# Five-layer graph network with edge features, then mixture-of-experts node head

A Trainium2 kernel in raw Bass, and a series of changes to it. Each change is traced through the code, then its result is given.

The first block sorts 53125 edges by destination tile into 232 groups of 256 slots, scatters slot records to DRAM, normalizes the node rows `h`, and transposes edge attributes into `attr_t`. The second block loops over L = 5 layers: each group passes through an edge MLP on the tensor engine, gathers node rows with an accumulating DMA, applies a ReLU, and is summed by matmul and then added into `agg`. After the groups, each layer runs a node MLP with two batch normalizations and adds the result to `h`. The third block normalizes `h` again and evaluates shared and routed experts. Named semaphores order the engines, and the `Link` helper orders dependent vector instructions by one increment and one wait each.

## The inputs

The reference program's inputs, by name, type and shape:

~~~text
x: float32 [3125, 256]
src: int32 [53125]
dst: int32 [53125]
edge_attr_16: float32 [53125, 16]
L0_gnn_ee_w1: float32 [5, 16, 256]
L0_gnn_ee_b1: float32 [5, 256]
L0_gnn_ee_w2: float32 [5, 256, 256]
L0_gnn_ee_b2: float32 [5, 256]
L0_gnn_eps: float32 [5]
L0_gnn_mlp_w1: float32 [5, 256, 512]
L0_gnn_mlp_b1: float32 [5, 512]
L0_gnn_bn1_g: float32 [5, 512]
L0_gnn_bn1_b: float32 [5, 512]
L0_gnn_mlp_w2: float32 [5, 512, 256]
L0_gnn_mlp_b2: float32 [5, 256]
L0_gnn_bn_g: float32 [5, 256]
L0_gnn_bn_b: float32 [5, 256]
L0_ffn_sW1: float32 [256, 256]
L0_ffn_sb1: float32 [256]
L0_ffn_sW2: float32 [256, 128]
L0_ffn_sb2: float32 [128]
L0_ffn_sW3: float32 [128, 256]
L0_ffn_sb3: float32 [256]
L0_ffn_eW1: float32 [4, 256, 128]
L0_ffn_eb1: float32 [4, 128]
L0_ffn_eW2: float32 [4, 128, 64]
L0_ffn_eb2: float32 [4, 64]
L0_ffn_eW3: float32 [4, 64, 256]
L0_ffn_eb3: float32 [4, 256]
L0_ffn_gW: float32 [256, 4]
L0_ffn_gb: float32 [4]
~~~

## The kernel

This version passes the check below. Parts that the changes do not touch are left out, as marked.

~~~python
import concourse.bass as bass
from concourse import mybir
from contextlib import ExitStack
F32 = mybir.dt.float32
F32R = mybir.dt.float32r
I32 = mybir.dt.int32
ALU = mybir.AluOpType
ACT = mybir.ActivationFunctionType
AX = mybir.AxisListType.X
ds = bass.ds
N, D, DE, L, E = 3125, 256, 16, 5, 53125
D2 = 2 * D
TP = 125
NT = N // TP
EC = E // TP
GS = 256
NG = (E + NT * (GS - 1)) // GS
SLOTS = NG * GS
UN = 8
NIT = NG // UN
assert NG % UN == 0 and N == NT * TP and E == EC * TP
RW = 2 + DE
SRC, DLOC, ATT = 0, 1, 2
EPS = 1e-5
BIG = 3.0e38
CH = [(t, min(4, NT - t)) for t in range(0, NT, 4)]
NCH = len(CH)
SB = 17
NSB = EC // SB
assert EC == SB * NSB
FILL = 58
NFILL = SLOTS // (128 * FILL)
assert SLOTS == NFILL * 128 * FILL
PK = 4
NPK = NG // PK
# ... lines 36 to 39 left out
    def __init__(self, eng, sem, base=0):
        self.eng, self.sem, self.base, self.n = eng, sem, base, 0
    def __call__(self, ins):
        self.n += 1
        ins.then_inc(self.sem, 1)
        self.eng.wait_ge(self.sem, self.base + self.n)
def gnn_moe_kernel(nc, x, src, dst, edge_attr, ee_w1, ee_b1, ee_w2, ee_b2, eps, mlp_w1, mlp_b1,
# ... lines 47 to 49 left out
    with ctx:
        def sb(name, shape, dt=F32):
            return ctx.enter_context(nc.sbuf_tensor(name, shape, dt))
        def sem(name):
            return ctx.enter_context(nc.semaphore(name))
        rec = nc.dram_tensor("slot_records", [SLOTS, RW], F32, kind="Internal").ap()
        attr_t = nc.dram_tensor("attributes_t", [4 * DE, SLOTS], F32, kind="Internal").ap()
        table = nc.dram_tensor("node_table", [N, D], F32, kind="Internal").ap()
# ... lines 58 to 103 left out
        KA = 4 * DE + 2
# ... lines 105 to 128 left out
        st_ln = sb("st_ln", [128, NT, 6])
        r_a, r_b, r_y, r_t, r_s, r_o = (sb(f"r{k}", [128, NT]) for k in range(6))
        sW1_s = sb("sW1_s", [128, 2, SH1])
        sW2_s = sb("sW2_s", [128, 2, SH2])
        sW3_s = sb("sW3_s", [128, D])
        eW1_s = sb("eW1_s", [128, NE, 2, EH1])
        eW2_s = sb("eW2_s", [128, NE, 2 * EH2])
        eW3_s = sb("eW3_s", [128, 2, D])
        gW_s = sb("gW_s", [128, 2, NE])
        gb_s = sb("gb_s", [128, NE])
        sb1_s = sb("sb1_s", [128, 2])
        sb2_s = sb("sb2_s", [128, 1])
        eb1_s = sb("eb1_s", [128, NE])
        eb2_s = sb("eb2_s", [128, 2])
        b_out = sb("b_out", [1 + NE, D])
        lg = sb("lg", [128, NT, NE])
        pr = sb("pr", [128, NT, NE])
        rk = sb("rk", [128, NE, NT])
        cmp = sb("cmp", [128, NT])
        w5 = sb("w5", [128, NT, 1 + NE])
        sel = sb("sel", [1 + NE, 2, 128])
        wT = sb("wT", [1 + NE, 2, 500])
        ps = ctx.enter_context(nc.psum_tensor("ps", [128, 8, 512], F32))
        edges_in, x_in, vec_in, moe_in = sem("edges_in"), sem("x_in"), sem("vec_in"), sem("moe_in")
        consts, pool_own = sem("consts"), sem("pool_own")
        zeros_made, filled = sem("zeros_made"), sem("filled")
        counts_made, sums_made, slots_made = sem("counts_made"), sem("sums_made"), sem("slots_made")
        pool_pace, dve_pace = sem("pool_pace"), sem("dve_pace")
        staged = sem("staged")
        scattered = [sem(f"scattered{b}") for b in range(2)]
        d_pre, d_lay, d_moe = sem("d_pre"), sem("d_lay"), sem("d_moe")
        att_loaded = [sem(f"att_loaded{b}") for b in range(2)]
        att_high, att_low, att_tr, att_ev = sem("att_high"), sem("att_low"), sem("att_tr"), sem("att_ev")
        att_out = [sem(f"att_out{b}") for b in range(2)]
        sqrt_ask, sqrt_done = sem("sqrt_ask"), sem("sqrt_done")
        h_rows, tab_made, tab_out = sem("h_rows"), sem("tab_made"), sem("tab_out")
        w_in, w_high, w_ready = sem("w_in"), sem("w_high"), sem("w_ready")
        m_in = sem("m_in")
        at_in = [sem(f"at_in{b}") for b in range(UN)]
        meta_in = [sem(f"meta_in{b}") for b in range(UN)]
        gathered = [sem(f"gathered{b}") for b in range(4)]
        mm1, mm2, mm3 = sem("mm1"), sem("mm2"), sem("mm3")
        hid_high, hid_low, e_out = sem("hid_high"), sem("hid_low"), sem("e_out")
        msg_high, msg_low, picked, added = sem("msg_high"), sem("msg_low"), sem("picked"), sem("added")
        z_tr, z_ev0, z_ev1 = sem("z_tr"), sem("z_ev0"), sem("z_ev1")
        u_mm, u_ev, bn1_ready = sem("u_mm"), sem("u_ev"), sem("bn1_ready")
        v_made, z2_mm, z2_ev, bn2_ready = sem("v_made"), sem("z2_mm"), sem("z2_ev"), sem("bn2_ready")
        zn_made, zn_tr = sem("zn_made"), sem("zn_tr")
        xr_in, y_made, y_tr, y_ev0, y_ev1 = sem("xr_in"), sem("y_made"), sem("y_tr"), sem("y_ev0"), sem("y_ev1")
        lg_mm, lg_ev, ex_ask, ex_done, w_made = (sem("lg_mm"), sem("lg_ev"), sem("ex_ask"),
                                                 sem("ex_done"), sem("w_made"))
        a_mm, a_ev, d_mm, d_ev = sem("a_mm"), sem("a_ev"), sem("d_mm"), sem("d_ev")
        out_made, out_done = sem("out_made"), sem("out_done")
        def rsqrt(link, dve, var, rows, n, asked):
            a, b, y, t = (r[0:rows, 0:n] for r in (r_a, r_b, r_y, r_t))
            link(nc.vector.tensor_scalar(a, var, EPS, None, ALU.add))
            nc.vector.reciprocal(b, a).then_inc(sqrt_ask, 1)
            dve.wait_ge(sqrt_done, asked)
            link(nc.vector.tensor_tensor(t, y, y, ALU.mult))
            link(nc.vector.tensor_tensor(t, t, a, ALU.mult))
            link(nc.vector.tensor_scalar(t, t, -0.5, 1.5, ALU.mult, ALU.add))
            link(nc.vector.tensor_tensor(y, y, t, ALU.mult))
            return y
        def sqrt_for(act, rows, n, asked):
            act.wait_ge(sqrt_ask, asked)
            nc.scalar.activation(r_y[0:rows, 0:n], r_b[0:rows, 0:n], ACT.Sqrt).then_inc(sqrt_done, 1)
        def layer_norm(link, dve, a, o, asked, made):
            for t in range(NT):
                nc.vector.bn_stats(st_ln[0:TP, t, :], a[0:TP, t, :]).then_inc(link.sem, 1)
            link.n += NT
            dve.wait_ge(link.sem, link.base + link.n)
            for t in range(NT):
                nc.vector.bn_aggr(mv[0:TP, t, :], st_ln[0:TP, t, :]).then_inc(link.sem, 1)
            link.n += NT
            dve.wait_ge(link.sem, link.base + link.n)
            y = rsqrt(link, dve, mv[0:TP, :, 1], TP, NT, asked)
            for t in range(NT):
                nc.vector.tensor_scalar(o[0:TP, t, :], a[0:TP, t, :], mv[0:TP, t, 0:1], y[0:TP, t:t + 1],
                                        ALU.subtract, ALU.mult).then_inc(made, 1)
        ctx.enter_context(nc.allow_non_contiguous_dma(reason="small vectors and slot records"))
        with nc.Block() as block:
            @block.sync
            def _(sp):
# ... lines 212 to 244 left out
                def load_att(it, b):
                    sp.dma_start(att_in[:, b, :, :].rearrange("p (k j) w -> p k (j w)", k=PK),
                                 rec[ds(it * PK * GS, PK * GS), :]
                                 .rearrange("(k p j) w -> p k (j w)", k=PK, p=128)).then_inc(att_loaded[b], 16)
                def store_att(it, b):
                    sp.wait_ge(att_ev, it + 1)
                    for half in range(2):
                        sp.dma_start(attr_t[half * 2 * DE:(half + 1) * 2 * DE, ds(it * PK * GS, PK * GS)],
                                     att_t[:, b, :]).then_inc(att_out[b], 16)
# ... lines 254 to 267 left out
            def _(pool):
                gp = nc.gpsimd
                gp.memset(ident[:, :], 0.0).then_inc(pool_own, 1)
                gp.memset(lower[:, :], 1.0).then_inc(pool_own, 1)
                gp.memset(ones[:, :], 1.0).then_inc(pool_own, 1)
                gp.memset(sel[:, :, :], 0.0).then_inc(pool_own, 1)
                pool.wait_ge(pool_own, 4)
                gp.affine_select(out=ident[:, :], in_=ident[:, :], compare_op=ALU.not_equal, fill=1.0,
                                 base=0, pattern=[[-1, 128]], channel_multiplier=1).then_inc(consts, 1)
                gp.affine_select(out=lower[:, :], in_=lower[:, :], compare_op=ALU.is_gt, fill=0.0,
                                 base=0, pattern=[[1, 128]], channel_multiplier=-1).then_inc(consts, 1)
                gp.affine_select(out=sel[:, :, :].rearrange("p q (r c) -> p q r c", r=2),
                                 in_=sel[:, :, :].rearrange("p q (r c) -> p q r c", r=2),
                                 compare_op=ALU.not_equal, fill=1.0, base=1,
                                 pattern=[[2, 2], [1, 2], [0, EH2]], channel_multiplier=-1).then_inc(consts, 1)
                gp.iota(iota_n[:, :], pattern=[[1, TP]], base=0, channel_multiplier=0,
                        allow_small_or_imprecise_dtypes=True).then_inc(consts, 1)
                gp.iota(part_id[:, :], pattern=[[0, 1]], base=0, channel_multiplier=1,
                        allow_small_or_imprecise_dtypes=True).then_inc(consts, 1)
                gp.iota(g_iota[:, :], pattern=[[1, NG]], base=0, channel_multiplier=0,
                        allow_small_or_imprecise_dtypes=True).then_inc(consts, 1)
                pool.wait_ge(filled, 16 * NFILL)
                def scatter(k, b):
                    pool.wait_ge(staged, 4 * (k + 1))
                    pool.sem_inc(pool_pace)
                    for c in range(SB):
                        gp.indirect_dma_start(rec, bass.IndirectOffsetOnAxis(ap=stage_ix[0:TP, b, c:c + 1], axis=0),
                                              stage[0:TP, b, c, :], None).then_inc(scattered[b], 16)
                with pool.Fori(0, NSB // 2) as i:
                    scatter(2 * i, 0)
                    scatter(2 * i + 1, 1)
                scatter(NSB - 1, 0)
            @block.scalar
            def _(act):
                act.wait_ge(zeros_made, 2)
                fill = rec.rearrange("(c p r) w -> c p r w", c=NFILL, p=128)
                for c in range(NFILL):
                    act.dma_start(fill[c], clear[:, :, :]).then_inc(filled, 16)
                act.wait_ge(edges_in, 48)
                act.wait_ge(slots_made, 1)
                def stage_block(k, b):
                    cols = ds(k * SB, SB)
                    o = stage[0:TP, b, :, :]
                    nc.scalar.copy(o[:, :, ATT:RW], attr_raw[:, cols, :]).then_inc(staged, 1)
                    nc.scalar.copy(o[:, :, DLOC], dloc[:, cols]).then_inc(staged, 1)
                    nc.scalar.copy(o[:, :, SRC].bitcast(I32), src_i[:, cols]).then_inc(staged, 1)
                    nc.scalar.copy(stage_ix[0:TP, b, :], slot_i[:, cols]).then_inc(staged, 1)
                stage_block(0, 0)
                stage_block(1, 1)
                with act.Fori(1, NSB // 2) as i:
                    for b in range(2):
                        act.wait_ge(scattered[b], i * 16 * SB)
                        stage_block(2 * i + b, b)
                act.wait_ge(scattered[0], NSB // 2 * 16 * SB)
                stage_block(NSB - 1, 0)
                sqrt_for(act, TP, NT, 1)
                def high_part(it, b, turn, first):
                    act.wait_ge(att_loaded[b], turn * 16)
                    if not first:
                        act.wait_ge(att_tr, it - 1)
                    nc.scalar.copy(att_hl[:, b, :, 0:DE].bitcast(F32R), att_in[:, b, :, ATT:RW]).then_inc(att_high, 1)
                def evacuate(it, b, turn, first):
                    act.wait_ge(att_tr, it + 1)
                    if not first:
                        act.wait_ge(att_out[b], (turn - 1) * 32)
                    nc.scalar.copy(att_t[:, b, :], ps[0:2 * DE, 2 * b:2 * b + 2, :]
                                   .rearrange("p a c -> p (a c)")).then_inc(att_ev, 1)
                for b in range(2):
                    high_part(b, b, 1, True)
                    evacuate(b, b, 1, True)
                with act.Fori(1, NPK // 2) as i:
                    for b in range(2):
                        high_part(2 * i + b, b, i + 1, False)
                        evacuate(2 * i + b, b, i + 1, False)
            @block.vector
            def _(dve):
                vc = nc.vector
                link = Link(dve, d_pre)
                link(vc.memset(clear[:, :, :], 0.0))
                vc.memset(clear[:, :, DLOC], -1.0).then_inc(zeros_made, 1)
                vc.memset(eW2_s[:, :, :], 0.0).then_inc(zeros_made, 1)
                vc.memset(at[4 * DE:KA, :, :].bitcast(F32), 1.0).then_inc(d_pre, 1)
                vc.memset(ones_c, 1.0).then_inc(d_pre, 1)
                vc.memset(bucket, 0.0).then_inc(d_pre, 1)
                vc.memset(counts[:, :], 0.0).then_inc(d_pre, 1)
                link.n += 4
                dve.wait_ge(d_pre, link.n)
                dve.wait_ge(edges_in, 48)
                link(vc.tensor_copy(dst_f, dst_i))
                for b in range(1, NT):
                    link(vc.scalar_tensor_tensor(out=bucket, in0=dst_f, scalar=float(b * TP), in1=bucket,
                                                 op0=ALU.is_ge, op1=ALU.add))
                link(vc.scalar_tensor_tensor(out=dloc, in0=bucket, scalar=-float(TP), in1=dst_f,
                                             op0=ALU.mult, op1=ALU.add))
                link(vc.memset(rank, 0.0))
                for b in range(NT):
                    link(vc.tensor_scalar(mask, bucket, float(b), None, ALU.is_equal))
                    link(vc.tensor_tensor_scan(prefix, ones_c, mask, 0.0, ALU.mult, ALU.add))
                    link(vc.tensor_copy(counts[0:TP, b:b + 1], prefix[:, EC - 1:EC]))
                    link(vc.tensor_tensor(part, mask, prefix, ALU.mult))
                    last = vc.tensor_tensor(rank, rank, part, ALU.add)
                    if b < NT - 1:
                        link(last)
                last.then_inc(counts_made, 1)
                dve.wait_ge(sums_made, 1)
                link(vc.tensor_scalar(cnt_i[:, :], ps[:, 1, 0:NT], float(GS - 1), None, ALU.add))
                link(vc.tensor_scalar(cnt_i[:, :], cnt_i[:, :], GS.bit_length() - 1, None,
                                      ALU.logical_shift_right))
                link(vc.tensor_copy(groups[:, :], cnt_i[:, :]))
                link(vc.tensor_tensor_scan(groups_end[:, :], ones[:, 0:NT], groups[:, :], 0.0,
                                           ALU.mult, ALU.add))
                link(vc.tensor_tensor(offset[:, :], groups_end[:, :], groups[:, :], ALU.subtract))
                link(vc.tensor_scalar(offset[:, :], offset[:, :], float(GS), -1.0, ALU.mult, ALU.add))
                link(vc.tensor_tensor(offset[:, :], offset[:, :], ps[:, 0, 0:NT], ALU.add))
                for b in range(NT):
                    link(vc.tensor_scalar(part, bucket, float(b), offset[0:TP, b:b + 1], ALU.is_equal, ALU.mult))
                    link(vc.tensor_tensor(rank, rank, part, ALU.add))
                vc.tensor_copy(slot_i, rank).then_inc(slots_made, 1)
                link(vc.memset(gt_f[:, :], 0.0))
                for b in range(NT - 1):
                    link(vc.scalar_tensor_tensor(out=gt_f[:, :], in0=g_iota[:, :], scalar=groups_end[0:1, b:b + 1],
                                                 in1=gt_f[:, :], op0=ALU.is_ge, op1=ALU.add))
                link(vc.tensor_copy(group_tile[:, :], gt_f[:, :]))
                link(vc.tensor_scalar(w1_low[:, :], part_id[:, :], float(4 * DE), None, ALU.is_equal))
                link(vc.tensor_scalar(w1_high[:, :], part_id[:, :], float(2 * DE), None, ALU.is_lt))
                link(vc.tensor_tensor(w1_high[:, :], w1_high[:, :], w1_low[:, :], ALU.add))
                link(vc.tensor_scalar(w1_low[:, :], w1_high[:, :], -1.0, 1.0, ALU.mult, ALU.add))
                dve.wait_ge(vec_in, 16 * (6 * L + 1))
                link(vc.tensor_scalar(vec_all[:, :, V_EPS], vec_all[:, :, V_EPS], 1.0, None, ALU.add))
                link(vc.memset(vec_all[:, :, V_FLOOR], 0.0))
                link(vc.memset(vec_all[:, L - 1:L, V_FLOOR], -BIG))
                dve.wait_ge(x_in, 16)
                layer_norm(link, dve, h, h, 1, h_rows)
                def low_part(it, b):
                    dve.wait_ge(att_high, it + 1)
                    vc.tensor_tensor(att_hl[:, b, :, DE:2 * DE], att_in[:, b, :, ATT:RW], att_hl[:, b, :, 0:DE],
                                     ALU.subtract).then_inc(att_low, 1)
                with dve.Fori(0, NPK // 2) as i:
                    for b in range(2):
                        low_part(2 * i + b, b)
            @block.tensor
            def _(pe):
                pe.wait_ge(counts_made, 1)
                pe.wait_ge(consts, 6)
                nc.tensor.matmul(ps[:, 0, 0:NT], lower[:, :], counts[:, :], start=True, stop=True)
                nc.tensor.matmul(ps[:, 1, 0:NT], ones[:, :], counts[:, :], start=True, stop=True)\
                    .then_inc(sums_made, 1)
                pe.wait_ge(slots_made, 1)
                def transposes(it, b, first):
                    pe.wait_ge(att_low, it + 1)
                    if not first:
                        pe.wait_ge(att_ev, it - 1)
                    for q in range(2 * PK):
                        c = q * 128
                        last = nc.tensor.transpose(ps[0:2 * DE, 2 * b + c // 512, c % 512:c % 512 + 128],
                                                   att_hl[:, b, q, :], ident[:, :])
                    last.then_inc(att_tr, 1)
                for b in range(2):
                    transposes(b, b, True)
                with pe.Fori(1, NPK // 2) as i:
                    for b in range(2):
                        transposes(2 * i + b, b, False)
        def groups_loop(eng, step):
            for b in range(UN):
                step(b, 0, b)
            with eng.Fori(1, NIT - 1) as i:
                for b in range(UN):
                    step(i * UN + b, i, b)
            for b in range(UN):
                step((NIT - 1) * UN + b, NIT - 1, b)
        def is_past(g, k):
            return not isinstance(g, int) or g >= k
        def has(g, k):
            return not isinstance(g, int) or g + k < NG
        LAG, LAG_A = 4, 5
        GATHER_LAG = 3
        with nc.Block() as block:
            @block.sync
            def _(sp):
                with sp.Fori(0, L) as l:
                    sp.wait_ge(h_rows, (l + 1) * NT)
                    for k in range(4):
                        sp.dma_start(w1_raw[k * DE:(k + 1) * DE, :],
                                     ee_w1[ds(l, 1), :, :].rearrange("a k d -> (a k) d")).then_inc(w_in, 16)
                    for k in range(2):
                        sp.dma_start(w1_raw[4 * DE + k:4 * DE + k + 1, :], ee_b1[ds(l, 1), :]).then_inc(w_in, 16)
                    sp.dma_start(w2_raw[:, :, :], ee_w2[ds(l, 1), :, :].rearrange("a (k p) d -> p (a k) d", p=128))\
                        .then_inc(w_in, 16)
                    sp.dma_start(b2_all[:, :], ee_b2[ds(l, 1), :].to_broadcast([128, D])).then_inc(w_in, 16)
                    def attributes(g, i, b):
                        if is_past(g, UN):
                            sp.wait_ge(mm1, l * NG + g - (UN - 1))
                        sp.dma_start(at[0:4 * DE, b, :].bitcast(F32), attr_t[:, ds(g * GS, GS)]).then_inc(at_in[b], 16)
                    def slots(g, i, b):
                        if is_past(g, UN):
                            sp.wait_ge(picked, l * NG + g - (UN - 1))
                            sp.wait_ge(msg_high, l * NG + g - (UN - 1))
                        sp.dma_start(meta[:, b, :, :].bitcast(F32), rec[ds(g * GS, GS), 0:ATT]
                                     .rearrange("(p j) w -> p j w", j=2)).then_inc(meta_in[b], 16)
                    for b in range(UN):
                        attributes(b, 0, b)
                        slots(b, 0, b)
                    for k in range(2):
                        sp.dma_start(m1[:, k, :], mlp_w1[ds(l, 1), k * 128:(k + 1) * 128, :]
                                     .rearrange("a p f -> (a p) f")).then_inc(m_in, 16)
                    for k in range(4):
                        sp.dma_start(m2[:, k, :], mlp_w2[ds(l, 1), k * 128:(k + 1) * 128, :]
                                     .rearrange("a p f -> (a p) f")).then_inc(m_in, 16)
                    with sp.Fori(1, NIT) as i:
                        for b in range(UN):
                            attributes(i * UN + b, i, b)
                            slots(i * UN + b, i, b)
            @block.gpsimd
            def _(pool):
                with pool.Fori(0, L) as l:
                    pool.wait_ge(tab_out, (l + 1) * 16)
                    pool.sem_inc(pool_pace)
                    def gather(g, i, b):
                        pool.wait_ge(meta_in[b], (l * NIT + i + 1) * 16)
                        pool.wait_ge(e_out, l * NG + g + 1)
                        pool.sem_inc(pool_pace)
                        for j in range(2):
                            nc.gpsimd.indirect_dma_start(
                                e_sb[:, b % 4, j, :], None, table,
                                bass.IndirectOffsetOnAxis(ap=meta[:, b, j, SRC:SRC + 1], axis=0),
                                compute_op=ALU.add).then_inc(gathered[b % 4], 16)
                    with pool.Fori(0, NIT) as i:
                        for b in range(UN):
                            gather(i * UN + b, i, b)
# ... lines 497 to 504 left out
            def _(act):
                with act.Fori(0, L) as l:
                    act.wait_ge(w_in, (l + 1) * 16 * 8)
                    nc.scalar.copy(w1_h[:, :], w1_raw[:, :]).then_inc(w_high, 1)
                    nc.scalar.copy(w2_h[:, :, :], w2_raw[:, :, :]).then_inc(w_high, 1)
                    act.wait_ge(tab_made, l + 1)
                    act.dma_start(table.rearrange("(t p) d -> p t d", p=TP), node_tab[0:TP, :, :])\
                        .then_inc(tab_out, 16)
                    def hidden_high(g, b):
                        act.wait_ge(mm1, l * NG + g + 1)
                        if is_past(g, 2):
                            act.wait_ge(mm2, l * NG + g - 1)
                        nc.scalar.activation(hid_h[:, b, :, :].rearrange("p a c -> p (a c)"), ps[:, b, :],
                                             ACT.Relu).then_inc(hid_high, 1)
                    def evacuate(g, i, b):
                        act.wait_ge(mm2, l * NG + g + 1)
                        if is_past(g, 4):
                            act.wait_ge(msg_low, l * NG + g - 3)
                        nc.scalar.copy(e_sb[:, b % 4, :, :].rearrange("p a c -> p (a c)"), ps[:, 2 + b % 2, :])\
                            .then_inc(e_out, 1)
                    def message_high(g, turn4, b):
                        act.wait_ge(gathered[b % 4], turn4 * 32)
                        if is_past(g, 2):
                            act.wait_ge(mm3, l * NG + g - 1)
                        nc.scalar.activation(msg_h[:, b % 2, :, :], e_sb[:, b % 4, :, :], ACT.Relu)\
                            .then_inc(msg_high, 1)
                    def turns4(g):
                        return l * (NG // 4) + g // 4 + 1
# ... lines 533 to 570 left out
                    for c, (t0, nt) in enumerate(CH):
                        for f in range(2):
                            a = z2[:, f, t0 * TP:(t0 + nt) * TP]
                            nc.scalar.activation(a, a, ACT.Identity, bias=r_o[:, f:f + 1],
                                                 scale=r_s[:, f:f + 1]).then_inc(zn_made, 1)
            def bn_affine(link, dve, n, v_g, v_b, asked, ready):
                y = rsqrt(link, dve, mv[:, 0:n, 1], 128, n, asked)
                link(nc.vector.tensor_tensor(r_s[:, 0:n], y, vec[:, v_g:v_g + n], ALU.mult))
                link(nc.vector.tensor_tensor(r_t[:, 0:n], mv[:, 0:n, 0], r_s[:, 0:n], ALU.mult))
                nc.vector.tensor_tensor(r_o[:, 0:n], vec[:, v_b:v_b + n], r_t[:, 0:n], ALU.subtract)\
                    .then_inc(ready, 1)
            @block.vector
            def _(dve):
                vc = nc.vector
                with dve.Fori(0, L) as l:
                    CL = 1 + 14 + 4 + 4
# ... lines 587 to 589 left out
                    vc.tensor_tensor(node_tab[0:TP, :, :], h[0:TP, :, :],
                                     b2_all[0:TP, :].unsqueeze(1).to_broadcast([TP, NT, D]), ALU.add)\
                        .then_inc(tab_made, 1)
                    link(vc.tensor_scalar(agg[0:TP, :, :], h[0:TP, :, :], vec[0:TP, V_EPS:V_EPS + 1], None, ALU.mult))
                    dve.wait_ge(w_high, (l + 1) * 2)
# ... lines 595 to 618 left out
                            in1=msg_h[:, b % 2, :, :].rearrange("p a c -> p (a c)").bitcast(F32), op0=ALU.max,
                            op1=ALU.subtract).then_inc(msg_low, 1)
                    def add_sums(g, b):
                        t = dve.value_load(group_tile[0:1, ds(g, 1)], min_val=0, max_val=NT - 1)
                        dve.wait_ge(mm3, l * NG + g + 1)
                        if is_past(g, 1):
                            dve.wait_ge(added, l * NG + g)
                        dst_tile = agg[0:TP, ds(t, 1), :].rearrange("p a d -> p (a d)")
                        vc.tensor_tensor(dst_tile, dst_tile, ps[0:TP, 4 + b % 2, 0:D], ALU.add).then_inc(added, 1)
                    hidden_low(0, 0)
                    def step(g, i, b):
                        if has(g, 1):
                            hidden_low(g + 1, (b + 1) % 2)
                        if is_past(g, GATHER_LAG):
                            bb = (b - GATHER_LAG) % UN
                            back = 0 if b >= GATHER_LAG else 1
                            message_low(g - GATHER_LAG, l * NIT + i - back + 1, bb)
                        if is_past(g, LAG_A):
                            add_sums(g - LAG_A, (b - LAG_A) % UN)
                    groups_loop(dve, step)
                    for k in range(NG - GATHER_LAG, NG + LAG_A - GATHER_LAG):
                        if k < NG:
                            message_low(k, l * NIT + NIT, k % UN)
                        k -= LAG_A - GATHER_LAG
                        add_sums(k, k % UN)
                    for c, (t0, nt) in enumerate(CH):
                        n = nt * TP
                        dve.wait_ge(z_tr, l * NCH + c + 1)
                        if c >= 2:
                            dve.wait_ge(u_mm, l * NCH * 4 + (c - 1) * 4)
                        vc.tensor_copy(zT[:, c % 2, 1, 0:n], ps[:, 7, 0:n]).then_inc(z_ev1, 1)
                        for f in range(4):
                            dve.wait_ge(u_ev, l * NCH * 4 + c * 4 + f + 1)
                            last = vc.bn_stats(st1[:, f, c, :], u[:, f, t0 * TP:t0 * TP + n])
                    link(last)
                    dve.sem_inc(dve_pace)
                    for f in range(4):
                        last = vc.bn_aggr(mv[:, f, :], st1[:, f, :, :].rearrange("p c s -> p (c s)"))
                    link(last)
                    bn_affine(link, dve, 4, V_G1, V_BB1, l * 2 + 2, bn1_ready)
                    for c, (t0, nt) in enumerate(CH):
                        for f in range(2):
                            dve.wait_ge(z2_ev, l * NCH * 2 + c * 2 + f + 1)
                            last = vc.bn_stats(st2[:, f, c, :], z2[:, f, t0 * TP:(t0 + nt) * TP])
                    link(last)
                    dve.sem_inc(dve_pace)
                    for f in range(2):
                        last = vc.bn_aggr(mv[:, f, :], st2[:, f, :, :].rearrange("p c s -> p (c s)"))
                    link(last)
                    bn_affine(link, dve, 2, V_G2, V_BB2, l * 2 + 3, bn2_ready)
                    for t in range(NT):
                        dve.wait_ge(zn_tr, l * NT + t + 1)
                        last = vc.scalar_tensor_tensor(out=h[0:TP, t, :], in0=ps[0:TP, t % 4, 0:D],
                                                       scalar=vec[0:TP, V_FLOOR:V_FLOOR + 1], in1=h[0:TP, t, :],
                                                       op0=ALU.max, op1=ALU.add)
                        last.then_inc(h_rows, 1)
                    dve.wait_ge(h_rows, (l + 2) * NT)
                    assert link.n == CL, link.n
            @block.tensor
            def _(pe):
                with pe.Fori(0, L) as l:
                    pe.wait_ge(w_ready, l + 1)
                    def hidden(g, turn, b):
                        pe.wait_ge(at_in[b], turn * 16)
                        if is_past(g, 2):
                            pe.wait_ge(hid_low, l * NG + g - 1)
                        for half in range(2):
                            last = nc.tensor.matmul(ps[:, b % 2, half * GS:(half + 1) * GS],
                                                    w1_s[:, half * 128:(half + 1) * 128], at[:, b, :],
                                                    start=True, stop=True)
                        last.then_inc(mm1, 1)
                    def edge_out(g, b):
                        pe.wait_ge(hid_low, l * NG + g + 1)
                        if is_past(g, 2):
                            pe.wait_ge(e_out, l * NG + g - 1)
                        s = b % 2
                        for j in range(2):
                            terms = [(a, w, k) for k in range(2)
                                     for a, w in ((hid_h, w2_h), (hid_h, w2_l), (hid_l, w2_h))]
                            for n, (a, w, k) in enumerate(terms):
                                last = nc.tensor.matmul(ps[:, 2 + s, j * D:(j + 1) * D],
                                                        a[:, s, k, j * 128:(j + 1) * 128], w[:, k, :],
                                                        start=(n == 0), stop=(n == len(terms) - 1))
                        last.then_inc(mm2, 1)
                    def sums(g, b):
                        pe.wait_ge(picked, l * NG + g + 1)
                        pe.wait_ge(msg_low, l * NG + g + 1)
                        if is_past(g, 2):
                            pe.wait_ge(added, l * NG + g - 1)
                        s = b % 2
                        for n, (j, m) in enumerate(((0, msg_h), (0, msg_l), (1, msg_h), (1, msg_l))):
                            last = nc.tensor.matmul(ps[0:TP, 4 + s, 0:D], pick[:, s, j, 0:TP], m[:, s, j, :],
# ... lines 711 to 713 left out
                    def step(g, i, b):
                        if has(g, 1):
                            hidden(g + 1, l * NIT + i + 1 + (b + 1) // UN, (b + 1) % UN)
                        edge_out(g, b)
                        if is_past(g, LAG):
                            sums(g - LAG, b)
# ... lines 720 to 723 left out
                    pe.wait_ge(m_in, (l + 1) * 16 * 6)
                    for c, (t0, nt) in enumerate(CH):
                        n = nt * TP
                        if c >= 1:
                            pe.wait_ge(z_ev0, l * NCH + c)
                            pe.wait_ge(z_ev1, l * NCH + c)
                        for half in range(2):
                            for t in range(nt):
                                last = nc.tensor.transpose(ps[:, 6 + half, t * TP:(t + 1) * TP],
                                                           agg[0:TP, t0 + t, half * 128:(half + 1) * 128],
                                                           ident[0:TP, 0:TP])
                        last.then_inc(z_tr, 1)
                        pe.wait_ge(z_ev0, l * NCH + c + 1)
                        pe.wait_ge(z_ev1, l * NCH + c + 1)
                        for f in range(4):
                            if c >= 1:
                                pe.wait_ge(u_ev, l * NCH * 4 + (c - 1) * 4 + f + 1)
                            for k in range(2):
                                last = nc.tensor.matmul(ps[:, f, 0:n], m1[:, k, f * 128:(f + 1) * 128],
                                                        zT[:, c % 2, k, 0:n], start=(k == 0), stop=(k == 1))
                            last.then_inc(u_mm, 1)
                    for c, (t0, nt) in enumerate(CH):
                        n = nt * TP
                        pe.wait_ge(v_made, l * NCH * 4 + c * 4 + 4)
                        if c >= 2:
                            pe.wait_ge(z2_ev, l * NCH * 2 + (c - 1) * 2)
                        for f in range(2):
                            for k in range(4):
                                last = nc.tensor.matmul(ps[:, (c % 2) * 2 + f, 0:n], m2[:, k, f * 128:(f + 1) * 128],
                                                        v[:, c % 2, k, 0:n], start=(k == 0), stop=(k == 3))
                            last.then_inc(z2_mm, 1)
                    for c, (t0, nt) in enumerate(CH):
                        pe.wait_ge(zn_made, l * NCH * 2 + c * 2 + 2)
                        for t in range(t0, t0 + nt):
                            if t >= 4:
                                pe.wait_ge(h_rows, (l + 1) * NT + t - 3)
                            for f in range(2):
                                last = nc.tensor.transpose(ps[0:TP, t % 4, f * 128:(f + 1) * 128],
                                                           z2[:, f, t * TP:(t + 1) * TP], ident[:, :])
                            last.then_inc(zn_tr, 1)
        with nc.Block() as block:
            @block.sync
            def _(sp):
                sp.dma_start(node_tab[0:TP, :, :], x.rearrange("(t p) d -> p t d", p=TP)).then_inc(xr_in, 16)
                for c, (t0, nt) in enumerate(CH):
                    sp.wait_ge(out_made, t0 + nt)
                    sp.dma_start(out.rearrange("(t p) d -> p t d", p=TP)[:, t0:t0 + nt, :],
                                 agg[0:TP, t0:t0 + nt, :]).then_inc(out_done, 16)
                sp.wait_ge(out_done, 16 * NCH)
            def h1_of(c):
                return zT[:, c % 2, :, :]
            def e1_of(c):
                return v[:, c % 2, :, :]
            h2_all = u_flat[:, 6400:7400].rearrange("p (s n) -> p s n", s=2)
            e2_all = u_flat[:, 7400:9400].rearrange("p (s q n) -> p s q n", s=2, q=2)
            def e2_of(c):
                return e2_all[:, c % 2, :, :]
            def units(c):
                t0, nt = CH[c]
                n = nt * TP
                y = [yT[:, k, t0 * TP:t0 * TP + n] for k in range(2)]
                got = [([(sW1_s[:, k, f * 128:(f + 1) * 128], y[k]) for k in range(2)],
                        sb1_s[:, f:f + 1], h1_of(c)[:, f, 0:n]) for f in range(2)]
                got += [([(eW1_s[:, e, k, :], y[k]) for k in range(2)],
                         eb1_s[:, e:e + 1], e1_of(c)[:, e, 0:n]) for e in range(NE)]
                got += [([(sW2_s[:, k, :], h1_of(c)[:, k, 0:n]) for k in range(2)],
                         sb2_s[:, 0:1], h2_all[:, c % 2, 0:n])]
                got += [([(eW2_s[:, 2 * q + r, :], e1_of(c)[:, 2 * q + r, 0:n]) for r in range(2)],
                         eb2_s[:, q:q + 1], e2_of(c)[:, q, 0:n]) for q in range(2)]
                return got
            @block.vector
            def _(dve):
# ... lines 796 to 798 left out
                link(vc.tensor_tensor(h[0:TP, :, :], h[0:TP, :, :], node_tab[0:TP, :, :], ALU.add))
                layer_norm(link, dve, h, agg, 2 * L + 2, y_made)
                for c, (t0, nt) in enumerate(CH):
                    n = nt * TP
# ... lines 803 to 811 left out
                def over(a):
                    return a.unsqueeze(2).to_broadcast([TP, NT, NE])
# ... lines 814 to 854 left out
            def _(act):
                sqrt_for(act, TP, NT, 2 * L + 2)
                for c, (t0, nt) in enumerate(CH):
                    n = nt * TP
                    act.wait_ge(y_tr, c + 1)
                    nc.scalar.copy(yT[:, 0, t0 * TP:t0 * TP + n], ps[:, 2 * (c % 2), 0:n]).then_inc(y_ev0, 1)
                for k in range(2):
                    act.wait_ge(ex_ask, k + 1)
                    nc.scalar.activation(pr[0:TP, :, :], lg[0:TP, :, :], ACT.Exp).then_inc(ex_done, 1)
                na = 0
                for c, (t0, nt) in enumerate(CH):
                    if c >= 2:
                        act.wait_ge(out_made, CH[c - 1][0])
                    for _, bias, where in units(c):
                        na += 1
                        act.wait_ge(a_mm, na)
                        nc.scalar.activation(where, ps[:, (na - 1) % 4, 0:nt * TP], ACT.Relu, bias=bias)\
                            .then_inc(a_ev, 1)
# ... lines 873 to 945 left out
_INS = ['x', 'src', 'dst', 'edge_attr_16', 'L0_gnn_ee_w1', 'L0_gnn_ee_b1', 'L0_gnn_ee_w2', 'L0_gnn_ee_b2',
# ... lines 947 to 950 left out
def kernel(**inputs):
# ... lines 952 to 957 left out
    for name in _INS:
        a = _np.ascontiguousarray(inputs[name])
        arrays[f"in_{name}_dram"] = a
        args.append(nc.dram_tensor(f"in_{name}_dram", a.shape, _mybir.dt.from_np(a.dtype), kind="ExternalInput").ap())
    args.append(nc.dram_tensor("out_dram", (3125, 256), _mybir.dt.float32, kind="ExternalOutput").ap())
# ... lines 963 to 966 left out
~~~

## The check

Each version is built for the chip and then run in the instruction-level simulator with its race detector on. The run must end, and the outputs must be finite and agree with the reference within bounds. A version can fail by a data race (a PSUM bank conflict among them), a semaphore race, a deadlock, NaN or inf, wrong values, a read of memory that it has not written, or a refusal by the build. The simulator fills memory that was never written with NaN and refuses most reads of bytes that still belong to an earlier tile.

## Change 1, to the kernel above

~~~diff
--- before.py
+++ after.py
@@ -161,7 +161,7 @@
         att_high, att_low, att_tr, att_ev = sem("att_high"), sem("att_low"), sem("att_tr"), sem("att_ev")
         att_out = [sem(f"att_out{b}") for b in range(2)]
         sqrt_ask, sqrt_done = sem("sqrt_ask"), sem("sqrt_done")
-        h_rows, tab_made, tab_out = sem("h_rows"), sem("tab_made"), sem("tab_out")
+        h_normed, tab_made, tab_out = sem("h_normed"), sem("tab_made"), sem("tab_out")
         w_in, w_high, w_ready = sem("w_in"), sem("w_high"), sem("w_ready")
         m_in = sem("m_in")
         at_in = [sem(f"at_in{b}") for b in range(UN)]
@@ -173,7 +173,7 @@
         z_tr, z_ev0, z_ev1 = sem("z_tr"), sem("z_ev0"), sem("z_ev1")
         u_mm, u_ev, bn1_ready = sem("u_mm"), sem("u_ev"), sem("bn1_ready")
         v_made, z2_mm, z2_ev, bn2_ready = sem("v_made"), sem("z2_mm"), sem("z2_ev"), sem("bn2_ready")
-        zn_made, zn_tr = sem("zn_made"), sem("zn_tr")
+        zn_made, zn_tr, h_added = sem("zn_made"), sem("zn_tr"), sem("h_added")
         xr_in, y_made, y_tr, y_ev0, y_ev1 = sem("xr_in"), sem("y_made"), sem("y_tr"), sem("y_ev0"), sem("y_ev1")
         lg_mm, lg_ev, ex_ask, ex_done, w_made = (sem("lg_mm"), sem("lg_ev"), sem("ex_ask"),
                                                  sem("ex_done"), sem("w_made"))
@@ -397,7 +397,7 @@
                 link(vc.memset(vec_all[:, :, V_FLOOR], 0.0))
                 link(vc.memset(vec_all[:, L - 1:L, V_FLOOR], -BIG))
                 dve.wait_ge(x_in, 16)
-                layer_norm(link, dve, h, h, 1, h_rows)
+                layer_norm(link, dve, h, h, 1, h_normed)
                 def low_part(it, b):
                     dve.wait_ge(att_high, it + 1)
                     vc.tensor_tensor(att_hl[:, b, :, DE:2 * DE], att_in[:, b, :, ATT:RW], att_hl[:, b, :, 0:DE],
@@ -445,7 +445,7 @@
             @block.sync
             def _(sp):
                 with sp.Fori(0, L) as l:
-                    sp.wait_ge(h_rows, (l + 1) * NT)
+                    sp.wait_ge(h_added, l * NT)
                     for k in range(4):
                         sp.dma_start(w1_raw[k * DE:(k + 1) * DE, :],
                                      ee_w1[ds(l, 1), :, :].rearrange("a k d -> (a k) d")).then_inc(w_in, 16)
@@ -651,7 +651,6 @@
                             dve.wait_ge(u_ev, l * NCH * 4 + c * 4 + f + 1)
                             last = vc.bn_stats(st1[:, f, c, :], u[:, f, t0 * TP:t0 * TP + n])
                     link(last)
-                    dve.sem_inc(dve_pace)
                     for f in range(4):
                         last = vc.bn_aggr(mv[:, f, :], st1[:, f, :, :].rearrange("p c s -> p (c s)"))
                     link(last)
@@ -661,7 +660,6 @@
                             dve.wait_ge(z2_ev, l * NCH * 2 + c * 2 + f + 1)
                             last = vc.bn_stats(st2[:, f, c, :], z2[:, f, t0 * TP:(t0 + nt) * TP])
                     link(last)
-                    dve.sem_inc(dve_pace)
                     for f in range(2):
                         last = vc.bn_aggr(mv[:, f, :], st2[:, f, :, :].rearrange("p c s -> p (c s)"))
                     link(last)
@@ -671,8 +669,8 @@
                         last = vc.scalar_tensor_tensor(out=h[0:TP, t, :], in0=ps[0:TP, t % 4, 0:D],
                                                        scalar=vec[0:TP, V_FLOOR:V_FLOOR + 1], in1=h[0:TP, t, :],
                                                        op0=ALU.max, op1=ALU.add)
-                        last.then_inc(h_rows, 1)
-                    dve.wait_ge(h_rows, (l + 2) * NT)
+                        last.then_inc(h_added, 1)
+                    dve.wait_ge(h_added, l * NT + NT)
                     assert link.n == CL, link.n
             @block.tensor
             def _(pe):
@@ -756,7 +754,7 @@
                         pe.wait_ge(zn_made, l * NCH * 2 + c * 2 + 2)
                         for t in range(t0, t0 + nt):
                             if t >= 4:
-                                pe.wait_ge(h_rows, (l + 1) * NT + t - 3)
+                                pe.wait_ge(h_added, l * NT + t - 3)
                             for f in range(2):
                                 last = nc.tensor.transpose(ps[0:TP, t % 4, f * 128:(f + 1) * 128],
                                                            z2[:, f, t * TP:(t + 1) * TP], ident[:, :])
~~~

The change splits `h_rows` into `h_normed` for the first `layer_norm` and `h_added` for the per-layer updates, rebases the waits, and drops both `dve.sem_inc(dve_pace)` lines. Two things are to be checked: whether the `layer_norm` writes to `h` are complete before the second block reads `h`, and whether `link(last)` alone orders every `bn_stats` write before the `bn_aggr` that reads it.

`layer_norm(link, dve, h, h, 1, h_normed)` ends in NT = 25 `tensor_scalar` writes to `h`, and `node_tab` and `agg` are computed from `h` on the same vector engine. The SP wait asks for 0 at `l` = 0, and the DMAs behind it fetch weights, attributes and slot records, not `h`. Between writes and reads the vector queue holds NPK = 58 `low_part` subtractions. The one for `it` = 2 waits for `att_high` 3; that `high_part` waits for `att_tr` 1; that transpose waits for `att_low` 1, raised when the first `low_part`, queued behind all 25 writes, completes. So `h` is whole. Afterwards 25 `h_added` increments per layer meet `l * NT + NT`.

The first statistics group issues 7 × 4 = 28 `bn_stats` into `st1`, the second 14 into `st2`. `link(last)` increments on the last one's completion and waits for it. The earlier ones come before that last one in the vector engine's in-order queue, so the same wait covers them too. Both groups are ordered.

Verdict: it passes the check.

Result: the version passed the check.

## Change 2, on top of change 1

~~~diff
--- before.py
+++ after.py
@@ -350,7 +350,7 @@
                 vc.memset(ones_c, 1.0).then_inc(d_pre, 1)
                 vc.memset(bucket, 0.0).then_inc(d_pre, 1)
                 vc.memset(counts[:, :], 0.0).then_inc(d_pre, 1)
-                link.n += 4
+                link.n += 3
                 dve.wait_ge(d_pre, link.n)
                 dve.wait_ge(edges_in, 48)
                 link(vc.tensor_copy(dst_f, dst_i))
@@ -651,6 +651,7 @@
                             dve.wait_ge(u_ev, l * NCH * 4 + c * 4 + f + 1)
                             last = vc.bn_stats(st1[:, f, c, :], u[:, f, t0 * TP:t0 * TP + n])
                     link(last)
+                    dve.sem_inc(dve_pace)
                     for f in range(4):
                         last = vc.bn_aggr(mv[:, f, :], st1[:, f, :, :].rearrange("p c s -> p (c s)"))
                     link(last)
@@ -660,6 +661,7 @@
                             dve.wait_ge(z2_ev, l * NCH * 2 + c * 2 + f + 1)
                             last = vc.bn_stats(st2[:, f, c, :], z2[:, f, t0 * TP:(t0 + nt) * TP])
                     link(last)
+                    dve.sem_inc(dve_pace)
                     for f in range(2):
                         last = vc.bn_aggr(mv[:, f, :], st2[:, f, :, :].rearrange("p c s -> p (c s)"))
                     link(last)
~~~

The change sets the manual addition to `link.n` after the opening memsets to 3 instead of 4, and puts a `dve.sem_inc(dve_pace)` after each `bn_stats` group. Two things are to be checked: whether `link.n` equals the number of increments issued on `d_pre` at each wait, and whether the `dve_pace` increments leave each `bn_aggr` ordered after the `bn_stats` writes it reads.

`link(vc.memset(clear[:, :, :], 0.0))` brings `d_pre` and `link.n` to 1. The next two memsets raise `zeros_made`; the four after them, on `at`, `ones_c`, `bucket` and `counts`, raise `d_pre`, so it climbs to 5. With `link.n += 3` the counter holds 4, and the wait passes while the `counts` memset is still pending. `link(vc.tensor_copy(dst_f, dst_i))` then sets `link.n` to 5 and waits for 5, a value the `counts` memset supplies. The copy's own increment is the sixth.

The next vector instruction is the first `scalar_tensor_tensor` of `for b in range(1, NT)`, which takes `in0=dst_f`. Its wait is met without the copy, and queue order in a deep pipeline does not make the copy's 425 columns complete. That is a data race on `dst_f`.

The `dve_pace` increments stand behind `link(last)`, whose wait covers the last `bn_stats`; they count on a separate semaphore and belong to the layer loop. The read of `dst_f` comes in the first block, long before that loop.

Verdict: it fails with a data race.

Result: the version failed with a data race.

~~~text
RaceCondition: Single-core race (core 0)
READ(u) without proper synchronization with prior op WRITE(u) which is DVE instruction #8, but this READ is only synchronized with DVE instructions through #7.
Prior Instruction I-547 : DVE TensorCopy wait:S[edges_in]>=48 out=[dt.float32@u_set+6800:[[12500, 125], [1, 425]]] in=[dt.int32@u_set+10625:[[12500, 125], [1, 425]]]  update:S[d_pre]++1
Current Instruction I-549 : DVE TensorScalarPtr wait:S[d_pre]>=5 out=[dt.float32@u_set+7225:[[12500, 125], [1, 425]]] in=[dt.float32@u_set+6800:[[12500, 125], [1, 425]], 125, dt.float32@u_set+7225:[[12500, 125], [1, 425]]] op0=AluOpType.is_ge reverse0=False op1=AluOpType.add reverse1=False apply_transpose=False is_tensor_scalar_addr=False is_scalar_tensor_tensor=True is_tensor_tensor_scan=False negate_second_output=False  update:S[d_pre]++1
~~~

## Change 3, to the kernel above

~~~diff
--- before.py
+++ after.py
@@ -651,7 +651,6 @@
                             dve.wait_ge(u_ev, l * NCH * 4 + c * 4 + f + 1)
                             last = vc.bn_stats(st1[:, f, c, :], u[:, f, t0 * TP:t0 * TP + n])
                     link(last)
-                    dve.sem_inc(dve_pace)
                     for f in range(4):
                         last = vc.bn_aggr(mv[:, f, :], st1[:, f, :, :].rearrange("p c s -> p (c s)"))
                     link(last)
@@ -661,7 +660,6 @@
                             dve.wait_ge(z2_ev, l * NCH * 2 + c * 2 + f + 1)
                             last = vc.bn_stats(st2[:, f, c, :], z2[:, f, t0 * TP:(t0 + nt) * TP])
                     link(last)
-                    dve.sem_inc(dve_pace)
                     for f in range(2):
                         last = vc.bn_aggr(mv[:, f, :], st2[:, f, :, :].rearrange("p c s -> p (c s)"))
                     link(last)
~~~

The change removes the two `dve.sem_inc(dve_pace)` lines that stand between the `bn_stats` groups and the `bn_aggr` calls of each layer. Two things are to be checked: whether `link(last)` by itself makes every write to `st1` and `st2` complete before `bn_aggr` reads it, and whether every remaining wait can be met without the `dve_pace` increments.

In each layer the first group issues NCH × 4 = 28 `bn_stats` into `st1`, ending with `f` = 3, `c` = 6; the second issues 14 into `st2`. `link(last)` attaches an increment to the last instruction itself and makes the vector engine wait for it. The Trainium skill (VectorE: DVE Perf Modes) says that a semaphore removes a stale same-engine read. The last write has the semaphore; each earlier one comes before it in the vector engine's in-order queue, so the same wait covers them all. The removed line stood behind that wait and nothing waits for `dve_pace`, so it carried none of this order.

The removed lines raised `dve_pace`. The waits that follow name other counters: `Link` waits on its own semaphore, of whose 23 steps per layer two `bn_affine` calls give 14 and four `link(last)` give 4. `rsqrt` raises `sqrt_ask` with its `reciprocal` before it waits for `sqrt_done`. PE raises `zn_tr` 25 times, and 25 updates of `h` raise `h_rows` to `(l + 2) * NT`. Every one keeps its increments.

Verdict: it passes the check.

Result: the version passed the check.
